# A change to a kernel

A Trainium2 kernel in raw Bass. Each change is traced through the code before it is run; then its result is given, and at the end why.

## The inputs

From the reference program:

~~~python
kernel_name = 'mk_lm_tower_d1_tok_ids512_r4_480511'
~~~

The reference program's inputs, by name, type and shape:

~~~text
x: int32 [32, 512]
L0_tok_emb_2: float32 [25000, 128]
L0_tok_emb_3: float32 [25000, 128]
L0_tok_emb_4: float32 [25000, 128]
L0_tok_proj_w: float32 [128, 384]
L0_tok_proj_b: float32 [128]
L0_attn_basis: float32 [128, 128]
L0_attn_q_coeffs: float32 [128, 128]
L0_attn_k_coeffs: float32 [128, 128]
L0_attn_v_coeffs: float32 [128, 128]
L0_attn_o_coeffs: float32 [128, 128]
L0_attn_decay_logit: float32 []
L0_attn_out_scale: float32 []
L0_ffn_w_gate: float32 [64, 128]
L0_ffn_w1: float32 [64, 64, 128]
L0_ffn_w2: float32 [64, 64, 128]
L0_ffn_w3: float32 [64, 64, 128]
L0_ffn_w_sg: float32 [256, 128]
L0_ffn_w_su: float32 [256, 128]
L0_ffn_w_sd: float32 [128, 256]
~~~

## The kernel

This version passes the check below. Parts that the changes do not touch are left out, as marked.

~~~python
from contextlib import ExitStack
import concourse.bass as bass
import numpy as np
from concourse import mybir
ALU = mybir.AluOpType
ACT = mybir.ActivationFunctionType
AX_X = mybir.AxisListType.X
F32 = mybir.dt.float32
F16 = mybir.dt.float16
I32 = mybir.dt.int32
U32 = mybir.dt.uint32
P = 128
SEQS, SEQ_LEN = 32, 512
CHUNKS = SEQ_LEN // P
VOCAB, BASE = 25000, 64.0
NGRAMS = 3
EXPERTS, INTER, TOP_K = 64, 64, 6
SHARED = 256 // P
POWERS = 2 * P + 1
EPS = 1e-5
HUGE = 3e38
E_NUMBER = float(np.e)
VALID = [(1, SEQ_LEN), (1, SEQ_LEN - 1), (2, SEQ_LEN - 1)]
GROUPS = (4, 8, 8, 8, 4)
FIRST = [sum(GROUPS[:g]) for g in range(len(GROUPS))]
GROUP_OF = [g for g, n in enumerate(GROUPS) for _ in range(n)]
LAST_OF = [FIRST[g] + GROUPS[g] - 1 for g in range(len(GROUPS))]
QUAD = 4
PAIRS = QUAD // 2
QUADS = [-(-(n * SEQ_LEN * TOP_K // P + EXPERTS - 1) // QUAD) for n in GROUPS]
QUAD0 = [sum(QUADS[:g]) for g in range(len(GROUPS) + 1)]
MAX_BLOCKS = max(QUADS) * QUAD
BLOCK_COLS = -(-MAX_BLOCKS // P)
CODE = float(2 ** 20 + 1)
SLOTS = 8
XN_RING, RANK_RING, RES_RING, ACC_RING, YG_RING = 4, 2, 2, 4, 8
X_RING, W_RING, Y_RING = 3, 4, 4
LAYOUTS = 2
BUFS = 3
ZERO_BLOCKS, ZERO_COLS = 64, 2 * QUAD * P
ZERO_PIECES = MAX_BLOCKS // ZERO_BLOCKS
def quads_in(t, fetches):
    if t >= SEQS + 2:
        return 5
    return 11 if fetches else 6
def rounds():
    dispatch, quads, combine = [], [], []
    next_q, next_c = 0, 0
    done_q = [0, 0]
    t = 0
    while next_c < SEQS:
        d = [t - 2] if 0 <= t - 2 < SEQS else []
        c = []
        if next_c < SEQS and done_q[-1] >= QUAD0[GROUP_OF[next_c] + 1]:
            c = [next_c]
        q = []
        got = next_c
        while len(q) < quads_in(t, bool(c)) and next_q < QUAD0[-1]:
            g = max(k for k in range(len(GROUPS)) if QUAD0[k] <= next_q)
            if t < LAST_OF[g] + (4 if g < 2 else 3) or (g >= BUFS and got <= LAST_OF[g - BUFS]):
                break
            q.append(next_q)
            next_q += 1
# ... lines 64 to 70 left out
def build(nc, x, emb, proj_t, rows, basis_t, coeff_t, wg_t, sg_t, su_t, sd_t, experts, x_dram, y_dram, out):
    ctx = ExitStack()
    with ctx:
        def sb(name, shape, dt=F32):
            return ctx.enter_context(nc.sbuf_tensor(name, shape, dt))
        def pb(name, shape, dt=F32):
            return ctx.enter_context(nc.psum_tensor(name, shape, dt))
        def sem(name):
            return ctx.enter_context(nc.semaphore(name))
# ... lines 80 to 86 left out
        ident = sb("ident", [P, P])
        ones16 = sb("ones16", [P, P], F16)
        before16 = sb("before16", [P, P], F16)
# ... lines 90 to 122 left out
        xn2 = sb("xn2", [P, XN_RING, CHUNKS, P])
# ... lines 124 to 132 left out
        total = sb("total", [P, CHUNKS])
        inv_total = sb("inv_total", [P, CHUNKS])
        mask16 = sb("mask16", [P, CHUNKS, EXPERTS], F16)
        seen16 = sb("seen16", [P, CHUNKS + 1, EXPERTS], F16)
        comb = sb("comb", [P, RANK_RING, CHUNKS, EXPERTS])
        rank = sb("rank", [P, RANK_RING, CHUNKS, EXPERTS])
        room = sb("room", [P, EXPERTS])
        room_code = sb("room_code", [P, EXPERTS])
        end_row = sb("end_row", [P, EXPERTS])
        old_row = sb("old_row", [P, EXPERTS])
        new_row = sb("new_row", [P, EXPERTS])
        step_row = sb("step_row", [P, EXPERTS])
        count_i = sb("count_i", [P, EXPERTS], I32)
# ... lines 146 to 158 left out
        place = sb("place", [P, CHUNKS, EXPERTS])
        in_new = sb("in_new", [P, CHUNKS, EXPERTS])
        place8 = sb("place8", [P, CHUNKS, 8])
        spent = sb("spent", [P, CHUNKS, TOP_K, EXPERTS], F16)
        idx = sb("idx", [P, SEQS, CHUNKS, TOP_K], U32)
        weight = sb("weight", [P, SEQS, CHUNKS, TOP_K])
        x_rows = sb("x_rows", [P, X_RING, QUAD, P])
# ... lines 166 to 174 left out
        ps_e = pb("ps_e", [P, SEQ_LEN])
        ps_x = pb("ps_x", [P, QUAD * P])
        ps_u = pb("ps_u", [P, QUAD * P])
        ps_y = [pb(f"ps_y{h}", [P, QUAD * P]) for h in range(2)]
        def chunked(t):
            return t[:, :].rearrange("p (c n) -> p c n", c=CHUNKS)
        early = y_got[:, :, :, :].rearrange("p a k d -> p (a k d)")
# ... lines 182 to 186 left out
        W = P + 3
        base = 9 * P + 3 * POWERS
        xf = early[:, base:base + 4 * W].rearrange("p (a t) -> p a t", a=4)
        tmp_f = early[:, base + 4 * W:base + 7 * W].rearrange("p (a t) -> p a t", a=3)
        id_f = h1[:, 0:NGRAMS, :]
        zeros = y_rows[:, :, :, :].rearrange("p a j d -> p (a j d)")
        s_xi = sem("s_xi")
        s_x = sem("s_x")
        s_small = sem("s_small")
# ... lines 196 to 245 left out
        s_mask = sem("s_mask")
        s_rank = sem("s_rank")
        s_laid = sem("s_laid")
        s_count_ps = sem("s_count_ps")
        s_owner = sem("s_owner")
        s_owner_row = [sem(f"s_owner_row{par}") for par in range(LAYOUTS)]
        s_idx = sem("s_idx")
        s_sent = [sem(f"s_sent{b}") for b in range(XN_RING)]
# ... lines 254 to 256 left out
        s_xc = sem("s_xc")
# ... lines 258 to 261 left out
        s_y = sem("s_y")
# ... lines 263 to 270 left out
        dispatch, quads, combine = rounds()
        ROUNDS = len(quads) + 3
# ... lines 273 to 276 left out
        def group_of_quad(q):
            return max(g for g in range(len(GROUPS)) if QUAD0[g] <= q)
# ... lines 279 to 299 left out
        def slot_ticks(t, slot):
            n = len(tick_plan[t])
            return tick_plan[t][n * slot // SLOTS:n * (slot + 1) // SLOTS]
        def sent_all(engine, g):
            for s in range(max(FIRST[g], LAST_OF[g] + 1 - XN_RING), LAST_OF[g] + 1):
                engine.wait_ge(s_sent[s % XN_RING], 16 * CHUNKS * TOP_K * (s // XN_RING + 1))
        def loads_of_x(g, engine):
            for q in range(QUAD0[g + 1] - X_RING, QUAD0[g + 1]):
                engine.wait_ge(s_x_load[q % X_RING], 16 * (q // X_RING + 1))
        def stores_of_y(g, engine):
            for q in range(QUAD0[g + 1] - Y_RING, QUAD0[g + 1]):
                engine.wait_ge(s_y_store[q % Y_RING], 16 * (q // Y_RING + 1))
        def combined_all(g, engine):
            for r in range(CHUNKS * (LAST_OF[g] + 1) - YG_RING, CHUNKS * (LAST_OF[g] + 1)):
# ... lines 314 to 402 left out
        def _(pool):
# ... lines 404 to 428 left out
            def send(s):
                g = GROUP_OF[s]
                if s == FIRST[g] and g >= BUFS:
                    loads_of_x(g - BUFS, pool)
                if s == FIRST[g] and g < BUFS:
                    pool.wait_ge(s_zeroed[g], 16 * ZERO_PIECES)
                pool.wait_ge(s_idx, s + 1)
                for c in range(CHUNKS):
                    for k in range(TOP_K):
                        pool.indirect_dma_start(x_dram[g % BUFS], bass.IndirectOffsetOnAxis(ap=idx[:, s, c, k:k + 1], axis=0),
                                                xn2[:, s % XN_RING, c, :], None).then_inc(s_sent[s % XN_RING], 16)
            def fetch(s, c):
                g = GROUP_OF[s]
# ... lines 442 to 452 left out
            pool.memset(ones16[:, :], 1.0).then_inc(s_const, 1)
            pool.memset(before16[:, :], 1.0).then_inc(s_const, 1)
            pool.wait_ge(s_const, 7)
            pool.affine_select(out=before16[:, :], in_=before16[:, :], compare_op=ALU.is_gt, fill=0.0,
                               base=0, pattern=[[1, P]], channel_multiplier=-1).then_inc(s_const, 1)
            pool.iota(block_no[:, :], [[1, BLOCK_COLS]], base=0, channel_multiplier=BLOCK_COLS).then_inc(s_const, 1)
            pool.wait_ge(s_power, 1)
            pool.affine_select(out=decay_mask, in_=decay_mask, compare_op=ALU.is_gt, fill=0.0,
                               base=0, pattern=[[-1, P]], channel_multiplier=1).then_inc(s_pow, 1)
            for t in range(ROUNDS):
                if t + 1 < SEQS:
                    embed(t + 1)
                for s in dispatch[t]:
                    send(s)
                for s in combine[t]:
                    for c in range(CHUNKS):
                        fetch(s, c)
        @block.scalar
        def _(act):
            def emb_out(s, n, ps):
                first, end = VALID[n]
                act.wait_ge(s_emb_ps, NGRAMS * s + n + 1)
                act.activation(emb_t[:, n, first:end], ps[:, first:end], ACT.Copy).then_inc(s_emb_act, 1)
            def turned(q):
                act.wait_ge(s_xc_ps, q + 1)
                act.activation(x_cols[:, q % 2, :], ps_x[:, :], ACT.Copy).then_inc(s_xc, 1)
            def up_gate(q):
                act.wait_ge(s_up_ps, q + 1)
                act.activation(gated[:, :], ps_u[:, 0:PAIRS * P], ACT.Silu).then_inc(s_gated, 1)
            def y_out(q):
# ... lines 483 to 485 left out
                elif q == 0:
                    for par in range(BUFS):
                        act.wait_ge(s_zeroed[par], 16 * ZERO_PIECES)
                for h in range(2):
                    act.activation(y_rows[:, q % Y_RING, h::2, :],
                                   ps_y[h][:, 0:PAIRS * P].rearrange("p (a d) -> p a d", a=PAIRS), ACT.Copy).then_inc(s_y, 1)
            act.wait_ge(s_ident, 3)
            for t in range(ROUNDS):
                a, b = t, t - 1
                for slot in range(SLOTS):
                    if a < SEQS:
                        if slot == 0:
                            emb_out(a, 0, ps_a)
                        if slot == 1:
# ... lines 500 to 528 left out
                            up_gate(u)
                        if y is not None:
                            y_out(y)
        @block.vector
        def _(dve):
            def modulo(dst, v, quotient, f, below_zero=False):
                dve.drain()
# ... lines 536 to 593 left out
            dve.tensor_copy(qk_w[:, :], ps_e[:, 0:P])
            dve.tensor_scalar(vo_w[:, :], ps_e[:, P:2 * P], scale[:, 0:1], None, ALU.mult).then_inc(s_av, 1)
            dve.memset(ones_e[:, :], 1.0)
            dve.wait_ge(s_const, 9)
            dve.tensor_copy(block_nf[:, :], block_no[:, :])
            dve.wait_ge(s_pow, 2)
            def layer_norm(dst, t, done):
# ... lines 601 to 626 left out
            def first_half(s, slot):
# ... lines 628 to 652 left out
                if slot == 7:
                    dve.wait_ge(s_h2_ps, s + 1)
                    dve.tensor_tensor(h2[:, s % 2, :, :], chunked(ps_b), h1[:, :, :], ALU.add).then_inc(s_h2, 1)
            def second_half(s, slot):
                ring = s % XN_RING
                if slot == 0:
                    if s >= XN_RING:
                        dve.wait_ge(s_sent[ring], 16 * CHUNKS * TOP_K * (s // XN_RING))
                    layer_norm(xn2[:, ring, :, :], h2[:, s % 2, :, :], s_xn2)
                if slot == 2:
                    dve.wait_ge(s_route_ps, s + 1)
                    dve.tensor_copy(logits[:, :, :], chunked(ps_e[:, 0:CHUNKS * EXPERTS])).then_inc(s_logits, 1)
                if slot in (3, 4):
                    m = slot - 3
                    dve.wait_ge(s_slin_ps, SHARED * s + m + 1)
                    dve.wait_ge(s_sgate, SHARED * s + m + 1)
                    dve.tensor_tensor(s_hid_t[:, m, :], s_gate_t[:, m, :], ps_e[:, :], ALU.mult).then_inc(s_shid, 1)
                if slot == 3:
                    for c in range(CHUNKS):
                        dve.max(top[:, c, :], logits[:, c, :])
                    dve.drain()
                    dve.tensor_tensor(expo[:, :, :], logits[:, :, :],
                                      top[:, :, 0:1].to_broadcast([P, CHUNKS, EXPERTS]), ALU.subtract).then_inc(s_shift, 1)
                    dve.memset(top[:, :, TOP_K:8], -HUGE)
                if slot == 4:
                    dve.drain()
                    for c in range(CHUNKS):
                        dve.match_replace(out=struck[:, c, :], in_to_replace=top[:, c, :], in_values=logits[:, c, :],
                                          imm_value=-HUGE)
                    dve.drain()
                    dve.tensor_tensor(mask16[:, :, :], struck[:, :, :], logits[:, :, :], ALU.not_equal)
                if slot == 5:
                    dve.wait_ge(s_sdown_ps, s + 1)
                    if s >= RES_RING:
                        dve.wait_ge(s_spill[s % RES_RING], 16 * (s // RES_RING))
                    dve.tensor_tensor(res[:, s % RES_RING, :, :], chunked(ps_d), h2[:, s % 2, :, :], ALU.add).then_inc(s_res, 1)
                    dve.memset(seen16[:, 0, :], 0.0)
                    for c in range(CHUNKS):
                        dve.drain()
                        last = dve.tensor_tensor(seen16[:, c + 1, :], seen16[:, c, :], mask16[:, c, :], ALU.add)
                    last.then_inc(s_mask, 1)
                    dve.wait_ge(s_exp, s + 1)
                    dve.tensor_tensor(struck[:, :, :], mask16[:, :, :], expo[:, :, :], ALU.mult)
                    dve.drain()
                    dve.tensor_reduce(total[:, :], struck[:, :, :], AX_X, ALU.add)
                    dve.drain()
                    dve.reciprocal(inv_total[:, :], total[:, :])
                    dve.drain()
                    dve.tensor_tensor(comb[:, s % RANK_RING, :, :], struck[:, :, :],
                                      inv_total[:, :, None].to_broadcast([P, CHUNKS, EXPERTS]), ALU.mult)
                if slot == 6:
                    dve.wait_ge(s_count_ps, s + 1)
                    dve.scalar_tensor_tensor(out=rank[:, s % RANK_RING, :, :], in0=chunked(ps_e[:, 0:CHUNKS * EXPERTS]), scalar=CODE,
                                             in1=mask16[:, :, :], op0=ALU.add, op1=ALU.mult).then_inc(s_rank, 1)
            def lay_out(s):
                g = GROUP_OF[s]
                if s == FIRST[g]:
                    dve.memset(room[:, :], 0.0)
                    dve.memset(end_row[:, :], 0.0)
                    dve.memset(given[:, :], 0.0)
                    dve.drain()
                dve.scalar_tensor_tensor(out=count_i[:, :], in0=ps_e[:, CHUNKS * EXPERTS:(CHUNKS + 1) * EXPERTS],
                                         scalar=float(P - 1), in1=room[:, :], op0=ALU.add, op1=ALU.subtract
                                         ).then_inc(s_laid, 1)
                dve.tensor_scalar(room_code[:, :], room[:, :], CODE, None, ALU.add)
                dve.tensor_tensor(old_row[:, :], end_row[:, :], room[:, :], ALU.subtract)
                dve.drain()
# ... lines 720 to 752 left out
            def find_places(s):
                shape = [P, CHUNKS, EXPERTS]
                ranked = rank[:, s % RANK_RING, :, :]
                dve.drain()
                dve.tensor_tensor(in_new[:, :, :], ranked, room_code[:, None, :].to_broadcast(shape), ALU.is_ge)
                dve.tensor_tensor(place[:, :, :], ranked, old_row[:, None, :].to_broadcast(shape), ALU.add)
                dve.drain()
                dve.tensor_tensor(in_new[:, :, :], in_new[:, :, :], step_row[:, None, :].to_broadcast(shape), ALU.mult)
                dve.drain()
                dve.tensor_tensor(place[:, :, :], place[:, :, :], in_new[:, :, :], ALU.add)
                dve.drain()
                for c in range(CHUNKS):
                    dve.max(place8[:, c, :], place[:, c, :])
                dve.drain()
                dve.tensor_scalar(idx[:, s, :, :], place8[:, :, 0:TOP_K], -CODE, None, ALU.add).then_inc(s_idx, 1)
            def find_weights(s, c):
                for k in range(TOP_K):
                    dve.scalar_tensor_tensor(out=spent[:, c, k, :], in0=place[:, c, :], scalar=place8[:, c, k:k + 1],
                                             in1=comb[:, s % RANK_RING, c, :], op0=ALU.is_equal, op1=ALU.mult,
                                             accum_out=weight[:, s, c, k:k + 1])
            def add_up(s, c):
                r = s * CHUNKS + c
                part = acc[:, s % ACC_RING, c, :]
                if c == 0:
                    dve.wait_ge(s_back[s % ACC_RING], 16 * (s // ACC_RING + 1))
                dve.wait_ge(s_y_got[r % YG_RING], 16 * TOP_K * (r // YG_RING + 1))
                for k in range(TOP_K):
                    dve.drain()
                    last = dve.scalar_tensor_tensor(out=part, in0=y_got[:, r % YG_RING, k, :], scalar=weight[:, s, c, k:k + 1],
                                                    in1=part, op0=ALU.mult, op1=ALU.add)
                last.then_inc(s_sum_chunk, 1)
                if c == CHUNKS - 1:
                    dve.drain()
                    dve.sem_inc(s_sum, 1)
# ... lines 787 to 789 left out
            for t in range(ROUNDS):
                a, b = t, t - 1
                for slot in range(SLOTS):
                    if 0 <= b < SEQS:
                        second_half(b, slot)
                    if a < SEQS:
                        first_half(a, slot)
                    if slot == 0:
                        for s in dispatch[t]:
                            find_places(s)
                    if slot % 2 == 1:
                        for s in dispatch[t]:
                            find_weights(s, slot // 2)
                    if slot % 2 == 1 and t:
                        for s in combine[t - 1]:
                            add_up(s, slot // 2)
# ... lines 806 to 811 left out
        def _(pe):
            def chunk(t, c):
                return t[:, c * P:(c + 1) * P]
# ... lines 815 to 886 left out
            def second_half(s, slot):
# ... lines 888 to 922 left out
                if slot == 6:
                    if s == 0:
                        pe.wait_ge(s_const, 8)
                    pe.wait_ge(s_mask, s + 1)
                    pe.matmul(ps_e[:, 0:CHUNKS * EXPERTS], before16[:, :], mask16[:, :, :], start=True, stop=False)
                    pe.matmul(ps_e[:, 0:CHUNKS * EXPERTS], ones16[:, :], seen16[:, 0:CHUNKS, :],
                              start=False, stop=True)
                    pe.matmul(ps_e[:, CHUNKS * EXPERTS:(CHUNKS + 1) * EXPERTS], ones16[:, :], seen16[:, CHUNKS, :],
                              start=True, stop=True).then_inc(s_count_ps, 1)
            def turn(q):
                pe.wait_ge(s_x_load[q % X_RING], 16 * (q // X_RING + 1))
                if q:
                    pe.wait_ge(s_xc, q)
                transposes(ps_x, [x_rows[:, q % X_RING, j, :] for j in range(QUAD)], s_xc_ps)
            def raise_(q):
                pe.wait_ge(s_xc, q + 1)
                pe.wait_ge(s_w_load[q % W_RING], 16 * QUAD * (q // W_RING + 1))
                if q:
                    pe.wait_ge(s_hid, q)
                for half in range(2):
                    for j in range(QUAD):
                        above = slice(INTER * (j % 2), INTER * (j % 2 + 1))
                        at = slice((half * PAIRS + j // 2) * P, (half * PAIRS + j // 2 + 1) * P)
                        last = pe.matmul(ps_u[above, at], w_exp[:, q % W_RING, j, half * INTER:(half + 1) * INTER],
                                         chunk(x_cols[:, q % 2, :], j), start=True, stop=True)
                last.then_inc(s_up_ps, 1)
            def lower(q):
                pe.wait_ge(s_hid, q + 1)
                if q:
                    pe.wait_ge(s_y, 2 * q)
                for j in range(QUAD):
                    above = slice(INTER * (j % 2), INTER * (j % 2 + 1))
                    last = pe.matmul(chunk(ps_y[j % 2], j // 2), chunk(hid[above, q % 2, :], j // 2),
                                     w_exp[above, q % W_RING, j, P:2 * P], start=True, stop=True)
                last.then_inc(s_y_ps, 1)
            for t in range(ROUNDS):
                a, b = t, t - 1
                for slot in range(SLOTS):
                    if a < SEQS:
                        first_half(a, slot)
                    if 0 <= b < SEQS:
                        second_half(b, slot)
                    for q, u, y in slot_ticks(t, slot):
                        if q is not None:
                            turn(q)
                        if u is not None:
                            raise_(u)
                        if y is not None:
                            lower(y)
def kernel(**inputs):
    import concourse.bacc as bacc
    from concourse.bass_utils import run_bass_kernel_spmd
    nc = bacc.Bacc("TRN2", target_bir_lowering=False, num_devices=1)
# ... lines 976 to 993 left out
    ap = {k: nc.dram_tensor(k, v.shape, mybir.dt.from_np(v.dtype), kind="ExternalInput").ap()
          for k, v in arrays.items()}
    out = nc.dram_tensor("out", (SEQS, SEQ_LEN, P), F32, kind="ExternalOutput").ap()
    x_dram = [nc.dram_tensor(f"x_dram{par}", (MAX_BLOCKS * P, P), F32, kind="Internal").ap() for par in range(BUFS)]
    y_dram = [nc.dram_tensor(f"y_dram{par}", (MAX_BLOCKS * P, P), F32, kind="Internal").ap() for par in range(BUFS)]
    build(nc, ap["x"], [ap["emb_2"], ap["emb_3"], ap["emb_4"]], ap["proj_t"], ap["rows"], ap["basis_t"],
          ap["coeff_t"], ap["wg_t"], ap["sg_t"], ap["su_t"], ap["sd_t"], ap["experts"],
# ... lines 1001 to 1003 left out
~~~

## The check

Each version is built for the chip and then run in the instruction-level simulator with its race detector on. The run must end, and the outputs must be finite and agree with the reference within bounds. A version can fail by a data race, a semaphore race, a deadlock, NaN or inf, wrong values, a read of memory that it has not written, or a refusal by the build. The simulator fills memory that was never written with NaN and refuses most reads of bytes that still belong to an earlier tile.

## Change 1, to the kernel above

~~~diff
--- before.py
+++ after.py
@@ -25,20 +25,39 @@
 FIRST = [sum(GROUPS[:g]) for g in range(len(GROUPS))]
 GROUP_OF = [g for g, n in enumerate(GROUPS) for _ in range(n)]
 LAST_OF = [FIRST[g] + GROUPS[g] - 1 for g in range(len(GROUPS))]
+SORTED = (9, 11, 13, 15, 17, 19, 20, 21, 22, 23, 24, 25, 27, 29)
+UNIT = 4
+CHUNK_ROWS = P * TOP_K + EXPERTS * (UNIT - 1)
+UNITS = CHUNK_ROWS // UNIT
+HALF = UNITS // 2
+HALVES = 2 * CHUNKS
+MIXED = [any(FIRST[g] <= s <= LAST_OF[g] for s in SORTED) for g in range(len(GROUPS))]
 QUAD = 4
 PAIRS = QUAD // 2
-QUADS = [-(-(n * SEQ_LEN * TOP_K // P + EXPERTS - 1) // QUAD) for n in GROUPS]
+def most_blocks(g):
+    if not MIXED[g]:
+        return GROUPS[g] * SEQ_LEN * TOP_K // P + EXPERTS - 1
+    rows = sum(CHUNKS * UNITS * UNIT if s in SORTED else SEQ_LEN * TOP_K + EXPERTS * (UNIT - 1)
+               for s in range(FIRST[g], LAST_OF[g] + 1))
+    return (rows + EXPERTS * (P - UNIT)) // P
+QUADS = [-(-most_blocks(g) // QUAD) for g in range(len(GROUPS))]
 QUAD0 = [sum(QUADS[:g]) for g in range(len(GROUPS) + 1)]
-MAX_BLOCKS = max(QUADS) * QUAD
+ZERO_BLOCKS = 64
+MAX_BLOCKS = -(-max(QUADS) * QUAD // ZERO_BLOCKS) * ZERO_BLOCKS
+SPARE_UNIT = MAX_BLOCKS * P // UNIT
+X_ROWS = MAX_BLOCKS * P + UNITS * UNIT
 BLOCK_COLS = -(-MAX_BLOCKS // P)
 CODE = float(2 ** 20 + 1)
 SLOTS = 8
 XN_RING, RANK_RING, RES_RING, ACC_RING, YG_RING = 4, 2, 2, 4, 8
 X_RING, W_RING, Y_RING = 3, 4, 4
+XS_RING = HALVES
 LAYOUTS = 2
 BUFS = 3
-ZERO_BLOCKS, ZERO_COLS = 64, 2 * QUAD * P
+ZERO_COLS = 2 * QUAD * P
 ZERO_PIECES = MAX_BLOCKS // ZERO_BLOCKS
+def sent_in(s):
+    return s + (3 if s in SORTED else 2)
 def quads_in(t, fetches):
     if t >= SEQS + 2:
         return 5
@@ -49,7 +68,7 @@
     done_q = [0, 0]
     t = 0
     while next_c < SEQS:
-        d = [t - 2] if 0 <= t - 2 < SEQS else []
+        d = [s for s in range(SEQS) if sent_in(s) == t]
         c = []
         if next_c < SEQS and done_q[-1] >= QUAD0[GROUP_OF[next_c] + 1]:
             c = [next_c]
@@ -57,7 +76,7 @@
         got = next_c
         while len(q) < quads_in(t, bool(c)) and next_q < QUAD0[-1]:
             g = max(k for k in range(len(GROUPS)) if QUAD0[k] <= next_q)
-            if t < LAST_OF[g] + (4 if g < 2 else 3) or (g >= BUFS and got <= LAST_OF[g - BUFS]):
+            if t < max(sent_in(s) for s in range(FIRST[g], LAST_OF[g] + 1)) + (2 if g < 2 else 1) or (g >= BUFS and got <= LAST_OF[g - BUFS]):
                 break
             q.append(next_q)
             next_q += 1
@@ -133,6 +152,34 @@
         total = sb("total", [P, CHUNKS])
         inv_total = sb("inv_total", [P, CHUNKS])
         mask16 = sb("mask16", [P, CHUNKS, EXPERTS], F16)
+        units_i = sb("units_i", [P, CHUNKS * EXPERTS], I32)
+        units = sb("units", [P, CHUNKS * EXPERTS])
+        units_hi = sb("units_hi", [P, CHUNKS * EXPERTS])
+        units_lo = sb("units_lo", [P, CHUNKS * EXPERTS])
+        units_pre = sb("units_pre", [P, CHUNKS + 1, EXPERTS])
+        not_first = sb("not_first", [P, CHUNKS * EXPERTS])
+        in_seq = sb("in_seq", [P, CHUNKS * EXPERTS])
+        in_chunk = sb("in_chunk", [P, CHUNKS * EXPERTS])
+        slot_of = sb("slot_of", [P, CHUNKS, EXPERTS])
+        old_unit = sb("old_unit", [P, EXPERTS])
+        room_unit = sb("room_unit", [P, EXPERTS])
+        step_unit = sb("step_unit", [P, EXPERTS])
+        from_unit = sb("from_unit", [P, CHUNKS * EXPERTS])
+        base_unit = sb("base_unit", [P, CHUNKS * EXPERTS])
+        goes_to = sb("goes_to", [P, CHUNKS * EXPERTS])
+        member = sb("member", [P, 2, CHUNKS, EXPERTS])
+        unit_at_i = sb("unit_at_i", [P, 2], I32)
+        unit_at = sb("unit_at", [P, 2])
+        spare_at = sb("spare_at", [P, 2])
+        target = sb("target", [P, 2, CHUNKS])
+        target_u = sb("target_u", [P, 2, CHUNKS, 2], U32)
+        pair_at = sb("pair_at", [EXPERTS, 2, SEQ_LEN], F16)
+        unit_of = sb("unit_of", [EXPERTS, 2, CHUNKS * UNITS], F16)
+        slot_no = sb("slot_no", [P, UNITS * UNIT], F16)
+        picks = sb("picks", [P, 2, UNIT, HALF])
+        x_sorted = sb("x_sorted", [HALF, XS_RING, UNIT * P])
+        rounded_i = sb("rounded_i", [P, EXPERTS], I32)
+        rounded = sb("rounded", [P, EXPERTS])
         seen16 = sb("seen16", [P, CHUNKS + 1, EXPERTS], F16)
         comb = sb("comb", [P, RANK_RING, CHUNKS, EXPERTS])
         rank = sb("rank", [P, RANK_RING, CHUNKS, EXPERTS])
@@ -159,7 +206,7 @@
         place = sb("place", [P, CHUNKS, EXPERTS])
         in_new = sb("in_new", [P, CHUNKS, EXPERTS])
         place8 = sb("place8", [P, CHUNKS, 8])
-        spent = sb("spent", [P, CHUNKS, TOP_K, EXPERTS], F16)
+        spent = sb("spent", [P, TOP_K, EXPERTS], F16)
         idx = sb("idx", [P, SEQS, CHUNKS, TOP_K], U32)
         weight = sb("weight", [P, SEQS, CHUNKS, TOP_K])
         x_rows = sb("x_rows", [P, X_RING, QUAD, P])
@@ -175,7 +222,8 @@
         ps_e = pb("ps_e", [P, SEQ_LEN])
         ps_x = pb("ps_x", [P, QUAD * P])
         ps_u = pb("ps_u", [P, QUAD * P])
-        ps_y = [pb(f"ps_y{h}", [P, QUAD * P]) for h in range(2)]
+        ps_c = pb("ps_c", [P, SEQ_LEN])
+        ps_y = [pb("ps_y", [P, QUAD * P]), ps_x]
         def chunked(t):
             return t[:, :].rearrange("p (c n) -> p c n", c=CHUNKS)
         early = y_got[:, :, :, :].rearrange("p a k d -> p (a k d)")
@@ -189,6 +237,7 @@
         xf = early[:, base:base + 4 * W].rearrange("p (a t) -> p a t", a=4)
         tmp_f = early[:, base + 4 * W:base + 7 * W].rearrange("p (a t) -> p a t", a=3)
         id_f = h1[:, 0:NGRAMS, :]
+        slot_no_i = picks[:, :, :, :].rearrange("p a i u -> p (a i u)").bitcast(I32)
         zeros = y_rows[:, :, :, :].rearrange("p a j d -> p (a j d)")
         s_xi = sem("s_xi")
         s_x = sem("s_x")
@@ -246,6 +295,18 @@
         s_mask = sem("s_mask")
         s_rank = sem("s_rank")
         s_laid = sem("s_laid")
+        s_slot_no = sem("s_slot_no")
+        s_unit_at = sem("s_unit_at")
+        s_slot_of = sem("s_slot_of")
+        s_member = sem("s_member")
+        s_target = sem("s_target")
+        s_turn_ps = sem("s_turn_ps")
+        s_turn = sem("s_turn")
+        s_picks_ps = sem("s_picks_ps")
+        s_picks = sem("s_picks")
+        s_sorted_ps = sem("s_sorted_ps")
+        s_sorted = sem("s_sorted")
+        s_unit_sent = [sem(f"s_unit_sent{b}") for b in range(XS_RING)]
         s_count_ps = sem("s_count_ps")
         s_owner = sem("s_owner")
         s_owner_row = [sem(f"s_owner_row{par}") for par in range(LAYOUTS)]
@@ -300,9 +361,23 @@
         def slot_ticks(t, slot):
             n = len(tick_plan[t])
             return tick_plan[t][n * slot // SLOTS:n * (slot + 1) // SLOTS]
+        def nth(s):
+            return sum(1 for u in SORTED if u < s)
+        def row_sent(engine, s):
+            n = sum(1 for v in range(s + 1) if v not in SORTED and v % XN_RING == s % XN_RING)
+            engine.wait_ge(s_sent[s % XN_RING], 16 * CHUNKS * TOP_K * n)
+        def units_sent(engine, s):
+            for b in range(XS_RING):
+                engine.wait_ge(s_unit_sent[b], 16 * (nth(s) + 1))
         def sent_all(engine, g):
-            for s in range(max(FIRST[g], LAST_OF[g] + 1 - XN_RING), LAST_OF[g] + 1):
-                engine.wait_ge(s_sent[s % XN_RING], 16 * CHUNKS * TOP_K * (s // XN_RING + 1))
+            by_rows = [s for s in range(FIRST[g], LAST_OF[g] + 1) if s not in SORTED]
+            by_units = [s for s in range(FIRST[g], LAST_OF[g] + 1) if s in SORTED]
+            for b in range(XN_RING):
+                last = [s for s in by_rows if s % XN_RING == b][-1:]
+                for s in last:
+                    row_sent(engine, s)
+            for s in by_units[-1:]:
+                units_sent(engine, s)
         def loads_of_x(g, engine):
             for q in range(QUAD0[g + 1] - X_RING, QUAD0[g + 1]):
                 engine.wait_ge(s_x_load[q % X_RING], 16 * (q // X_RING + 1))
@@ -433,6 +508,16 @@
                 if s == FIRST[g] and g < BUFS:
                     pool.wait_ge(s_zeroed[g], 16 * ZERO_PIECES)
                 pool.wait_ge(s_idx, s + 1)
+                if s in SORTED:
+                    for h in range(HALVES):
+                        pool.wait_ge(s_sorted, HALVES * nth(s) + h + 1)
+                        if h == 0:
+                            pool.wait_ge(s_target, nth(s) + 1)
+                        pool.indirect_dma_start(x_dram[g % BUFS].rearrange("(u i) d -> u (i d)", i=UNIT),
+                                                bass.IndirectOffsetOnAxis(ap=target_u[0:HALF, nth(s) % 2, h // 2, h % 2:h % 2 + 1],
+                                                                          axis=0),
+                                                x_sorted[:, h, :], None).then_inc(s_unit_sent[h], 16)
+                    return
                 for c in range(CHUNKS):
                     for k in range(TOP_K):
                         pool.indirect_dma_start(x_dram[g % BUFS], bass.IndirectOffsetOnAxis(ap=idx[:, s, c, k:k + 1], axis=0),
@@ -456,6 +541,8 @@
             pool.affine_select(out=before16[:, :], in_=before16[:, :], compare_op=ALU.is_gt, fill=0.0,
                                base=0, pattern=[[1, P]], channel_multiplier=-1).then_inc(s_const, 1)
             pool.iota(block_no[:, :], [[1, BLOCK_COLS]], base=0, channel_multiplier=BLOCK_COLS).then_inc(s_const, 1)
+            pool.iota(unit_at_i[:, :], [[HALF, 2]], base=0, channel_multiplier=1).then_inc(s_unit_at, 1)
+            pool.iota(slot_no_i, [[1, UNITS * UNIT]], base=1, channel_multiplier=0).then_inc(s_slot_no, 1)
             pool.wait_ge(s_power, 1)
             pool.affine_select(out=decay_mask, in_=decay_mask, compare_op=ALU.is_gt, fill=0.0,
                                base=0, pattern=[[-1, P]], channel_multiplier=1).then_inc(s_pow, 1)
@@ -463,10 +550,14 @@
                 if t + 1 < SEQS:
                     embed(t + 1)
                 for s in dispatch[t]:
-                    send(s)
+                    if s not in SORTED:
+                        send(s)
                 for s in combine[t]:
                     for c in range(CHUNKS):
                         fetch(s, c)
+                for s in dispatch[t]:
+                    if s in SORTED:
+                        send(s)
         @block.scalar
         def _(act):
             def emb_out(s, n, ps):
@@ -489,10 +580,29 @@
                 for h in range(2):
                     act.activation(y_rows[:, q % Y_RING, h::2, :],
                                    ps_y[h][:, 0:PAIRS * P].rearrange("p (a d) -> p a d", a=PAIRS), ACT.Copy).then_inc(s_y, 1)
+            def turn_out(s, part):
+                n = nth(s)
+                act.wait_ge(s_turn_ps, 3 * n + part + 1)
+                if n >= 2:
+                    act.wait_ge(s_picks_ps, HALVES * (n - 1))
+                if part == 0:
+                    act.activation(pair_at[:, n % 2, :], ps_c[0:EXPERTS, :], ACT.Copy).then_inc(s_turn, 1)
+                else:
+                    act.activation(unit_of[:, n % 2, (part - 1) * 2 * UNITS:part * 2 * UNITS], ps_c[0:EXPERTS, 0:2 * UNITS],
+                                   ACT.Copy).then_inc(s_turn, 1)
+            def sorted_rows(s, h):
+                n = HALVES * nth(s) + h
+                act.wait_ge(s_sorted_ps, n + 1)
+                if nth(s):
+                    act.wait_ge(s_unit_sent[h], 16 * nth(s))
+                act.activation(x_sorted[:, h, :], ps_c[0:HALF, :], ACT.Copy).then_inc(s_sorted, 1)
             act.wait_ge(s_ident, 3)
             for t in range(ROUNDS):
                 a, b = t, t - 1
                 for slot in range(SLOTS):
+                    for s in dispatch[t]:
+                        if s in SORTED:
+                            sorted_rows(s, slot)
                     if a < SEQS:
                         if slot == 0:
                             emb_out(a, 0, ps_a)
@@ -529,6 +639,8 @@
                             up_gate(u)
                         if y is not None:
                             y_out(y)
+                    if t - 2 in SORTED and slot in (2, 4, 6):
+                        turn_out(t - 2, slot // 2 - 1)
         @block.vector
         def _(dve):
             def modulo(dst, v, quotient, f, below_zero=False):
@@ -594,6 +706,17 @@
             dve.tensor_copy(qk_w[:, :], ps_e[:, 0:P])
             dve.tensor_scalar(vo_w[:, :], ps_e[:, P:2 * P], scale[:, 0:1], None, ALU.mult).then_inc(s_av, 1)
             dve.memset(ones_e[:, :], 1.0)
+            dve.memset(not_first[:, :], 1.0)
+            dve.drain()
+            for c in range(CHUNKS):
+                dve.memset(not_first[:, c * EXPERTS:c * EXPERTS + 1], 0.0)
+            dve.memset(units_pre[:, 0, :], 0.0)
+            dve.wait_ge(s_unit_at, 1)
+            dve.tensor_copy(unit_at[:, :], unit_at_i[:, :])
+            dve.drain()
+            dve.tensor_scalar(spare_at[:, :], unit_at[:, :], float(SPARE_UNIT), None, ALU.add)
+            dve.wait_ge(s_slot_no, 1)
+            dve.tensor_copy(slot_no[:, :], slot_no_i)
             dve.wait_ge(s_const, 9)
             dve.tensor_copy(block_nf[:, :], block_no[:, :])
             dve.wait_ge(s_pow, 2)
@@ -656,8 +779,10 @@
             def second_half(s, slot):
                 ring = s % XN_RING
                 if slot == 0:
-                    if s >= XN_RING:
-                        dve.wait_ge(s_sent[ring], 16 * CHUNKS * TOP_K * (s // XN_RING))
+                    if s - XN_RING in SORTED:
+                        dve.wait_ge(s_sorted_ps, HALVES * (nth(s - XN_RING) + 1))
+                    elif s >= XN_RING:
+                        row_sent(dve, s - XN_RING)
                     layer_norm(xn2[:, ring, :, :], h2[:, s % 2, :, :], s_xn2)
                 if slot == 2:
                     dve.wait_ge(s_route_ps, s + 1)
@@ -686,11 +811,15 @@
                     if s >= RES_RING:
                         dve.wait_ge(s_spill[s % RES_RING], 16 * (s // RES_RING))
                     dve.tensor_tensor(res[:, s % RES_RING, :, :], chunked(ps_d), h2[:, s % 2, :, :], ALU.add).then_inc(s_res, 1)
-                    dve.memset(seen16[:, 0, :], 0.0)
-                    for c in range(CHUNKS):
+                    if s in SORTED:
                         dve.drain()
-                        last = dve.tensor_tensor(seen16[:, c + 1, :], seen16[:, c, :], mask16[:, c, :], ALU.add)
-                    last.then_inc(s_mask, 1)
+                        dve.sem_inc(s_mask, 1)
+                    else:
+                        dve.memset(seen16[:, 0, :], 0.0)
+                        for c in range(CHUNKS):
+                            dve.drain()
+                            last = dve.tensor_tensor(seen16[:, c + 1, :], seen16[:, c, :], mask16[:, c, :], ALU.add)
+                        last.then_inc(s_mask, 1)
                     dve.wait_ge(s_exp, s + 1)
                     dve.tensor_tensor(struck[:, :, :], mask16[:, :, :], expo[:, :, :], ALU.mult)
                     dve.drain()
@@ -700,10 +829,87 @@
                     dve.drain()
                     dve.tensor_tensor(comb[:, s % RANK_RING, :, :], struck[:, :, :],
                                       inv_total[:, :, None].to_broadcast([P, CHUNKS, EXPERTS]), ALU.mult)
-                if slot == 6:
+                if slot == 6 and s in SORTED:
+                    count_units(s)
+                if slot == 6 and s not in SORTED:
                     dve.wait_ge(s_count_ps, s + 1)
                     dve.scalar_tensor_tensor(out=rank[:, s % RANK_RING, :, :], in0=chunked(ps_e[:, 0:CHUNKS * EXPERTS]), scalar=CODE,
                                              in1=mask16[:, :, :], op0=ALU.add, op1=ALU.mult).then_inc(s_rank, 1)
+            def by_chunk(t):
+                return t[:, :].rearrange("p (c e) -> p c e", c=CHUNKS)
+            def count_units(s):
+                before = ps_e[:, 0:CHUNKS * EXPERTS]
+                dve.wait_ge(s_count_ps, s + 1)
+                dve.tensor_scalar(units_i[:, :], ps_e[:, CHUNKS * EXPERTS:2 * CHUNKS * EXPERTS], float(UNIT - 1), None, ALU.add)
+                dve.drain()
+                dve.tensor_scalar(units_i[:, :], units_i[:, :], 2, None, ALU.arith_shift_right)
+                dve.drain()
+                dve.tensor_copy(units[:, :], units_i[:, :])
+                dve.drain()
+                dve.tensor_tensor_scan(units_hi[:, :], not_first[:, :], units[:, :], 0.0, ALU.mult, ALU.add)
+                for c in range(CHUNKS):
+                    dve.tensor_tensor(units_pre[:, c + 1, :], units_pre[:, c, :], by_chunk(units)[:, c, :], ALU.add)
+                    dve.drain()
+                dve.tensor_tensor(units_lo[:, :], units_hi[:, :], units[:, :], ALU.subtract)
+                dve.scalar_tensor_tensor(out=by_chunk(in_seq), in0=units_pre[:, 0:CHUNKS, :], scalar=float(UNIT),
+                                         in1=chunked(before), op0=ALU.mult, op1=ALU.add)
+                dve.drain()
+                dve.scalar_tensor_tensor(out=in_chunk[:, :], in0=units_lo[:, :], scalar=float(UNIT), in1=before,
+                                         op0=ALU.mult, op1=ALU.add)
+                dve.scalar_tensor_tensor(out=rank[:, s % RANK_RING, :, :], in0=by_chunk(in_seq), scalar=CODE,
+                                         in1=mask16[:, :, :], op0=ALU.add, op1=ALU.mult)
+                dve.drain()
+                dve.sem_inc(s_rank, 1)
+                if nth(s):
+                    dve.wait_ge(s_turn_ps, 3 * (nth(s) - 1) + 1)
+                dve.scalar_tensor_tensor(out=slot_of[:, :, :], in0=by_chunk(in_chunk), scalar=1.0, in1=mask16[:, :, :],
+                                         op0=ALU.add, op1=ALU.mult).then_inc(s_slot_of, 1)
+            def find_units(s):
+                n = nth(s)
+                shape = [P, CHUNKS, EXPERTS]
+                dve.drain()
+                dve.tensor_tensor(by_chunk(goes_to), by_chunk(units_lo), units_pre[:, 0:CHUNKS, :], ALU.subtract)
+                dve.tensor_scalar(old_unit[:, :], old_row[:, :], 1.0 / UNIT, -float(SPARE_UNIT), ALU.mult, ALU.add)
+                dve.tensor_scalar(room_unit[:, :], room_code[:, :], -CODE, 1.0 / UNIT, ALU.add, ALU.mult)
+                dve.tensor_scalar(step_unit[:, :], step_row[:, :], 1.0 / UNIT, None, ALU.mult)
+                dve.drain()
+                dve.tensor_tensor(by_chunk(from_unit), by_chunk(goes_to), room_unit[:, None, :].to_broadcast(shape), ALU.add)
+                dve.tensor_tensor(by_chunk(base_unit), old_unit[:, None, :].to_broadcast(shape), by_chunk(goes_to), ALU.subtract)
+                if n:
+                    dve.wait_ge(s_turn_ps, 3 * n)
+                for h in range(2):
+                    at = unit_at[:, h:h + 1]
+                    dve.drain()
+                    dve.tensor_scalar(goes_to[:, :], from_unit[:, :], at, None, ALU.is_le)
+                    dve.tensor_scalar(member[:, h, :, :], by_chunk(units_lo), at, None, ALU.is_le)
+                    dve.drain()
+                    dve.tensor_tensor(by_chunk(goes_to), by_chunk(goes_to), step_unit[:, None, :].to_broadcast(shape), ALU.mult)
+                    dve.scalar_tensor_tensor(out=member[:, h, :, :], in0=by_chunk(units_hi), scalar=at, in1=member[:, h, :, :],
+                                             op0=ALU.is_gt, op1=ALU.mult)
+                    dve.drain()
+                    dve.tensor_tensor(goes_to[:, :], goes_to[:, :], base_unit[:, :], ALU.add)
+                    dve.drain()
+                    dve.tensor_tensor(by_chunk(goes_to), by_chunk(goes_to), member[:, h, :, :], ALU.mult)
+                    dve.drain()
+                    dve.tensor_reduce(target[:, h, :], by_chunk(goes_to), AX_X, ALU.add)
+                dve.drain()
+                dve.sem_inc(s_member, 1)
+                if n >= 2:
+                    for b in range(XS_RING):
+                        dve.wait_ge(s_unit_sent[b], 16 * (n - 1))
+                for h in range(2):
+                    last = dve.tensor_scalar(target_u[:, n % 2, :, h], target[:, h, :], spare_at[:, h:h + 1], None, ALU.add)
+                last.then_inc(s_target, 1)
+            def pick(s, h):
+                n = HALVES * nth(s) + h
+                dve.wait_ge(s_picks_ps, n + 1)
+                if n >= 2:
+                    dve.wait_ge(s_sorted_ps, n - 1)
+                at = h % 2 * HALF * UNIT
+                dve.tensor_tensor(picks[:, n % 2, :, :].rearrange("p i u -> p u i"),
+                                  ps_c[:, 0:HALF * UNIT].rearrange("p (u i) -> p u i", i=UNIT),
+                                  slot_no[:, at:at + HALF * UNIT].rearrange("p (u i) -> p u i", i=UNIT),
+                                  ALU.is_equal).then_inc(s_picks, 1)
             def lay_out(s):
                 g = GROUP_OF[s]
                 if s == FIRST[g]:
@@ -711,9 +917,22 @@
                     dve.memset(end_row[:, :], 0.0)
                     dve.memset(given[:, :], 0.0)
                     dve.drain()
-                dve.scalar_tensor_tensor(out=count_i[:, :], in0=ps_e[:, CHUNKS * EXPERTS:(CHUNKS + 1) * EXPERTS],
-                                         scalar=float(P - 1), in1=room[:, :], op0=ALU.add, op1=ALU.subtract
-                                         ).then_inc(s_laid, 1)
+                if s in SORTED:
+                    dve.drain()
+                    dve.tensor_scalar(rounded[:, :], units_pre[:, CHUNKS, :], float(UNIT), None, ALU.mult)
+                elif MIXED[g]:
+                    dve.tensor_scalar(rounded_i[:, :], ps_e[:, CHUNKS * EXPERTS:(CHUNKS + 1) * EXPERTS], float(UNIT - 1), None,
+                                      ALU.add)
+                    dve.drain()
+                    dve.tensor_scalar(rounded_i[:, :], rounded_i[:, :], 2, 2, ALU.arith_shift_right, ALU.logical_shift_left)
+                    dve.drain()
+                    dve.tensor_copy(rounded[:, :], rounded_i[:, :])
+                else:
+                    dve.tensor_copy(rounded[:, :], ps_e[:, CHUNKS * EXPERTS:(CHUNKS + 1) * EXPERTS])
+                dve.drain()
+                dve.sem_inc(s_laid, 1)
+                dve.scalar_tensor_tensor(out=count_i[:, :], in0=rounded[:, :], scalar=float(P - 1), in1=room[:, :],
+                                         op0=ALU.add, op1=ALU.subtract)
                 dve.tensor_scalar(room_code[:, :], room[:, :], CODE, None, ALU.add)
                 dve.tensor_tensor(old_row[:, :], end_row[:, :], room[:, :], ALU.subtract)
                 dve.drain()
@@ -766,8 +985,9 @@
                 dve.drain()
                 dve.tensor_scalar(idx[:, s, :, :], place8[:, :, 0:TOP_K], -CODE, None, ALU.add).then_inc(s_idx, 1)
             def find_weights(s, c):
+                dve.drain()
                 for k in range(TOP_K):
-                    dve.scalar_tensor_tensor(out=spent[:, c, k, :], in0=place[:, c, :], scalar=place8[:, c, k:k + 1],
+                    dve.scalar_tensor_tensor(out=spent[:, k, :], in0=place[:, c, :], scalar=place8[:, c, k:k + 1],
                                              in1=comb[:, s % RANK_RING, c, :], op0=ALU.is_equal, op1=ALU.mult,
                                              accum_out=weight[:, s, c, k:k + 1])
             def add_up(s, c):
@@ -790,16 +1010,19 @@
             for t in range(ROUNDS):
                 a, b = t, t - 1
                 for slot in range(SLOTS):
+                    for s in dispatch[t]:
+                        if s in SORTED:
+                            pick(s, slot)
                     if 0 <= b < SEQS:
                         second_half(b, slot)
                     if a < SEQS:
                         first_half(a, slot)
-                    if slot == 0:
-                        for s in dispatch[t]:
-                            find_places(s)
-                    if slot % 2 == 1:
-                        for s in dispatch[t]:
-                            find_weights(s, slot // 2)
+                    if slot == 0 and 0 <= t - 2 < SEQS:
+                        find_places(t - 2)
+                    if slot == 1 and t - 2 in SORTED:
+                        find_units(t - 2)
+                    if slot % 2 == 1 and 0 <= t - 2 < SEQS:
+                        find_weights(t - 2, slot // 2)
                     if slot % 2 == 1 and t:
                         for s in combine[t - 1]:
                             add_up(s, slot // 2)
@@ -924,6 +1147,11 @@
                     if s == 0:
                         pe.wait_ge(s_const, 8)
                     pe.wait_ge(s_mask, s + 1)
+                    if s in SORTED:
+                        pe.matmul(ps_e[:, 0:CHUNKS * EXPERTS], before16[:, :], mask16[:, :, :], start=True, stop=True)
+                        pe.matmul(ps_e[:, CHUNKS * EXPERTS:2 * CHUNKS * EXPERTS], ones16[:, :], mask16[:, :, :],
+                                  start=True, stop=True).then_inc(s_count_ps, 1)
+                        return
                     pe.matmul(ps_e[:, 0:CHUNKS * EXPERTS], before16[:, :], mask16[:, :, :], start=True, stop=False)
                     pe.matmul(ps_e[:, 0:CHUNKS * EXPERTS], ones16[:, :], seen16[:, 0:CHUNKS, :],
                               start=False, stop=True)
@@ -933,6 +1161,8 @@
                 pe.wait_ge(s_x_load[q % X_RING], 16 * (q // X_RING + 1))
                 if q:
                     pe.wait_ge(s_xc, q)
+                if lowered:
+                    pe.wait_ge(s_y, 2 * lowered)
                 transposes(ps_x, [x_rows[:, q % X_RING, j, :] for j in range(QUAD)], s_xc_ps)
             def raise_(q):
                 pe.wait_ge(s_xc, q + 1)
@@ -948,6 +1178,7 @@
                 last.then_inc(s_up_ps, 1)
             def lower(q):
                 pe.wait_ge(s_hid, q + 1)
+                pe.wait_ge(s_xc, turned)
                 if q:
                     pe.wait_ge(s_y, 2 * q)
                 for j in range(QUAD):
@@ -955,20 +1186,63 @@
                     last = pe.matmul(chunk(ps_y[j % 2], j // 2), chunk(hid[above, q % 2, :], j // 2),
                                      w_exp[above, q % W_RING, j, P:2 * P], start=True, stop=True)
                 last.then_inc(s_y_ps, 1)
+            def bank_free(n):
+                if turns:
+                    pe.wait_ge(s_turn, turns)
+                if n:
+                    pe.wait_ge(s_sorted, n)
+            def turn_units(s, part):
+                bank_free(sorts)
+                if part == 0:
+                    pe.wait_ge(s_slot_of, nth(s) + 1)
+                    for c in range(CHUNKS):
+                        last = pe.transpose(chunk(ps_c, c)[0:EXPERTS, :], slot_of[:, c, :], ident[:, :])
+                else:
+                    pe.wait_ge(s_member, nth(s) + 1)
+                    for n in range(4):
+                        last = pe.transpose(ps_c[0:EXPERTS, n * HALF:(n + 1) * HALF],
+                                            member[0:HALF, n % 2, 2 * (part - 1) + n // 2, :], ident[0:HALF, 0:HALF])
+                last.then_inc(s_turn_ps, 1)
+            def pick(s, h):
+                n, ring, c = HALVES * nth(s) + h, nth(s) % 2, h // 2
+                bank_free(n)
+                units = unit_of[:, ring, h * HALF:(h + 1) * HALF]
+                pe.matmul(ps_c[:, 0:HALF * UNIT], pair_at[:, ring, c * P:(c + 1) * P],
+                          units[:, :, None].to_broadcast([EXPERTS, HALF, UNIT]), start=True, stop=True).then_inc(s_picks_ps, 1)
+            def sort(s, h):
+                n, c = HALVES * nth(s) + h, h // 2
+                pe.wait_ge(s_picks, n + 1)
+                for i in range(UNIT):
+                    last = pe.matmul(ps_c[0:HALF, i * P:(i + 1) * P], picks[:, n % 2, i, :], xn2[:, s % XN_RING, c, :],
+                                     start=True, stop=True)
+                last.then_inc(s_sorted_ps, 1)
+            turned, lowered = 0, 0
+            turns, sorts = 0, 0
             for t in range(ROUNDS):
                 a, b = t, t - 1
                 for slot in range(SLOTS):
+                    by_units = [s for s in dispatch[t] if s in SORTED]
+                    for s in by_units:
+                        pick(s, slot)
                     if a < SEQS:
                         first_half(a, slot)
+                    for s in by_units:
+                        sort(s, slot)
+                        sorts += 1
                     if 0 <= b < SEQS:
                         second_half(b, slot)
                     for q, u, y in slot_ticks(t, slot):
                         if q is not None:
                             turn(q)
+                            turned = q + 1
                         if u is not None:
                             raise_(u)
                         if y is not None:
                             lower(y)
+                            lowered = y + 1
+                    if t - 2 in SORTED and slot in (2, 4, 6):
+                        turn_units(t - 2, slot // 2 - 1)
+                        turns += 1
 def kernel(**inputs):
     import concourse.bacc as bacc
     from concourse.bass_utils import run_bass_kernel_spmd
@@ -994,7 +1268,7 @@
     ap = {k: nc.dram_tensor(k, v.shape, mybir.dt.from_np(v.dtype), kind="ExternalInput").ap()
           for k, v in arrays.items()}
     out = nc.dram_tensor("out", (SEQS, SEQ_LEN, P), F32, kind="ExternalOutput").ap()
-    x_dram = [nc.dram_tensor(f"x_dram{par}", (MAX_BLOCKS * P, P), F32, kind="Internal").ap() for par in range(BUFS)]
+    x_dram = [nc.dram_tensor(f"x_dram{par}", (X_ROWS, P), F32, kind="Internal").ap() for par in range(BUFS)]
     y_dram = [nc.dram_tensor(f"y_dram{par}", (MAX_BLOCKS * P, P), F32, kind="Internal").ap() for par in range(BUFS)]
     build(nc, ap["x"], [ap["emb_2"], ap["emb_3"], ap["emb_4"]], ap["proj_t"], ap["rows"], ap["basis_t"],
           ap["coeff_t"], ap["wg_t"], ap["sg_t"], ap["su_t"], ap["sd_t"], ap["experts"],
~~~

### Trace

1. Hunks in order.
 - Constants: SORTED, UNIT=4, CHUNK_ROWS=960, UNITS=240, HALF=120, HALVES=8; new QUADS, MAX_BLOCKS, SPARE_UNIT, X_ROWS, sent_in.
 - rounds(): dispatch at s+2 or s+3; new quad gate.
 - SBUF: about thirty buffers added, `spent` shrunk. PSUM: `ps_c` added, `ps_y[1]` is now `ps_x`. `slot_no_i` is a view of `picks`. Twelve semaphore names added.
 - Waits: row_sent, units_sent, sent_all.
 - Pool: unit scatter, two iotas, sorted sends after fetches.
 - ACT: turn_out, sorted_rows.
 - DVE: setup, ring wait, s_mask, count_units, find_units, pick, lay_out, find_weights, loop.
 - PE: count matmuls, ps_x waits, turn_units, pick, sort.
 - x_dram has X_ROWS rows.

2. Sizes. Group 0: 159 blocks, 40 quads. Group 1 (9, 11 sorted): 7680+19584+7936=35200, 275 blocks, 69 quads. Group 2: 36352, 284, 71 quads. Group 3: 38080, 297, 75 quads. Group 4: 21568, 168, 42 quads. MAX_BLOCKS=320, ZERO_PIECES=5, SPARE_UNIT=10240, X_ROWS=41920, or 10480 units. The largest spare unit is 10240+239=10479, in bounds. BLOCK_COLS goes from 2 to 3; the owner code is left out, so nothing is claimed of it.

3. Space. Eleven 1 KiB buffers, x_sorted 16 KiB, unit_of and picks 3840 B each, and the rest make about 42 KiB net. The total cannot be formed, as most buffers are left out. PSUM: ps_a, ps_b, ps_d, ps_e, ps_x, ps_u and the former two ps_y are eight banks if the left-out lines hold only those seen in use; one ps_y gives its place to ps_c, so the number is unchanged.

4. Do the counts come out right? For sorted s, PE writes before-counts per chunk in ps_e columns 0:256 and totals in 256:512, exactly the bank. `units_i` becomes (count+3)>>2. The scan with `not_first` zero at each chunk head gives the inclusive sum, and `units_lo` the exclusive one. `units_pre[c+1]` is the per-expert sum, drained each turn. in_seq = 4*units_pre+before, in_chunk = 4*units_lo+before. Each stt has one PSUM input, which the Trainium skill's PSUM page allows. The drain before `dve.sem_inc(s_rank, 1)` closes the last reads of ps_e.

5. Is the target unit the same place as idx? idx = in_seq+old_row, plus step_row when in_seq ≥ room. The unit gives unit_at - units_lo + units_pre + old_row/4, plus step/4 when `from_unit <= at`, i.e. units_lo-units_pre+room/4 ≤ unit. Same condition in units, provided room is a multiple of 4. Unsorted members of mixed groups round with `2, 2, arith_shift_right, logical_shift_left`, and blocks are 128 rows, so room stays aligned. SPARE_UNIT is subtracted in old_unit and added in `spare_at`; a unit without member gets 10240+unit. Values are small integers, exact in fp32.

6. Does sorting pick the right token? pair_at holds in_chunk+1 ≤ 960, exact in fp16. Columns of unit_of: part 1 transposes chunks 0 and 1, halves 0 and 1, 4*120=480 columns; part 2 starts at 480. pick reads h*120, where h=2c+half. Out is 128 x 480, compared with slot_no from h%2*480, 1-based by `base=1`. Empty units compare 0 with at least 1 and give zero rows. Sort writes 120 x 512, one bank. Every matmul is its own group, so first_mm clearing bits harms no sum.

7. Is ps_c ordered? First trip, s=9, t=12: pick waits s_turn 3. DVE waits s_picks_ps 1, reads, s_picks 1; sort waits s_picks 1; ACT waits s_sorted_ps 1, copies, s_sorted 1; slot 1 pick waits s_sorted 1. Middle trip s=21, t=24: turns of 22 in slots 2, 4, 6 wait for `sorts`, and slot 3's pick waits for `turns`. Last, s=29, n=104..111: same pattern. No two engines hold the bank together: closed by `bank_free`.

8. Rings. pair_at/unit_of n%2: `act.wait_ge(s_picks_ps, HALVES * (n - 1))` covers every pick of n-2. picks ring 2: DVE waits s_sorted_ps n-1. x_sorted[h]: ACT waits s_unit_sent[h] 16*nth. target_u ring 2: DVE waits 16*(n-1) on all eight. slot_of waits the first turn of the previous one, member waits 3*n. picks first holds the iota; s_slot_no orders DVE's copy, and pick comes later on DVE behind drains.

9. xn2 ring and s_sent. Ring 0 sends unsorted 0,4,8,12,16,28; second_half(20) waits row_sent(16), five batches. second_half(24) waits s_sorted_ps for 20. Before 28's increments begin, 16's were awaited, so no mixed batch meets a wait. Ring 1 has 1 and 5 only; second_half(9) waits for 5. Ring 2 likewise skips 22, with 18 awaited there. Unit semaphores: the next increment on h follows ACT's wait. Closed.

10. ps_x shared. turn waits s_xc q and s_y 2*lowered; lower waits s_xc turned and s_y 2*q. Both ACT readers are thus finished before PE overwrites. ACT's tick must do turned(q) before y_out; that line is left out, but up_gate then y_out is printed in tick order.

11. Deadlock? Slot order: PE pick, first_half, sort; DVE pick first; ACT sorted_rows first. ACT waits for PE's sort, behind PE first_half of the same slot. A cycle needs first_half to want ACT work of the same slot; those lines are partly left out. DVE find_units at t=24 (s=22) waits for the sends of 20 at t=23, which need ACT of t=23. No cycle in printed lines. Quad loads: group 1 starts no earlier than 16, sends end at 14; group 2's gate is 23, but 69 quads at 6 or 11 a round push it later.

12. lay_out: `s_laid` follows a drain after the last ps_e read; count_i comes from rounded. units_pre of s is still there, since the next count_units is at slot 6 of the following round. `spent` reuse has a drain first.

13. Do scatters overlap? Within one DMA, targets are distinct, which the Trainium skill's DMA page demands of scatter indices. Across chunks, h=1 and h=3 both send empty units near 216..239 to the same spare units, and pool puts no wait between them. Both write zeros, and no load reads the spare rows. By the DMA page nothing orders these writes, so a detector resolving actual rows could report them. The passing kernel's 24 open scatters per sequence into one x_dram show that whole-tensor overlap is not reported, but their rows are disjoint. This stays possible, not certain.

14. Weighing: values, rings and banks close. The riskiest new access is the PE/DVE/ACT sharing of ps_c, closed by `bank_free` and `pe.wait_ge(s_picks, n + 1)`. Remaining risks are the unordered spare-unit writes first, then the hidden same-slot ordering in first_half. The forecast is a pass.

Verdict before the run: it passes the check (chance of passing: 70 in 100).

### Result

The version failed with a data race.

~~~text
RaceCondition: Single-core race (core 0)
WRITE(x_dram1) without proper synchronization with prior op WRITE(x_dram1) that updates s_unit_sent1 to 16, but this WRITE only waited on s_unit_sent1 >= 0. Both are SDMA packets (numbered per (queue, engine) ring, over the whole run, in the order their producers registered them): prior is packet #409 on SWDGE queue 0 (qPoolDynamic) engine 12; current is packet #411 on SWDGE queue 0 (qPoolDynamic) engine 13: different SDMA engines of one queue, and nothing but a waited semaphore orders packets across engines. Remedy: wait the earlier DMA's semaphore before issuing the later one, or keep every  [cut]
Prior Instruction I-20075 :  PL DMACopy out=[dt.float32@x_dram1_set:[[512, 10480], [1, 512]]] in=[dt.float32@x_sorted_set+512:[[4096, 120], [1, 512]], dt.uint32@target_u_set+1:[[16, 120], [1, 1]], R[Pool_last_index_20073]] queue=qPoolDynamic mode=Copy oob_is_err=True cce_op=AluOpType.bypass single_packet=False ant_dge_precooked=False  update:S[s_unit_sent1]+=16
Current Instruction I-20083 :  PL DMACopy out=[dt.float32@x_dram1_set:[[512, 10480], [1, 512]]] in=[dt.float32@x_sorted_set+1536:[[4096, 120], [1, 512]], dt.uint32@target_u_set+3:[[16, 120], [1, 1]], R[Pool_last_index_20081]] queue=qPoolDynamic mode=Copy oob_is_err=True cce_op=AluOpType.bypass single_packet=False ant_dge_precooked=False  update:S[s_unit_sent3]+=16
~~~

## Trying a fix

Step 13 found this: packets #409 and #411 on engines 12 and 13 come from h=1 (`s_unit_sent1`) and h=3 (`s_unit_sent3`), both writing shared spare units of x_dram1. Each chunk needs its own spare range; the ACT wait already orders later reuse by the same h.

~~~diff
--- before.py
+++ after.py
@@ -46,5 +46,5 @@
 MAX_BLOCKS = -(-max(QUADS) * QUAD // ZERO_BLOCKS) * ZERO_BLOCKS
 SPARE_UNIT = MAX_BLOCKS * P // UNIT
-X_ROWS = MAX_BLOCKS * P + UNITS * UNIT
+X_ROWS = MAX_BLOCKS * P + CHUNKS * UNITS * UNIT
 BLOCK_COLS = -(-MAX_BLOCKS // P)
 CODE = float(2 ** 20 + 1)
@@ -875,5 +875,7 @@
                 dve.drain()
                 dve.tensor_tensor(by_chunk(from_unit), by_chunk(goes_to), room_unit[:, None, :].to_broadcast(shape), ALU.add)
-                dve.tensor_tensor(by_chunk(base_unit), old_unit[:, None, :].to_broadcast(shape), by_chunk(goes_to), ALU.subtract)
+                for c in range(CHUNKS):
+                    dve.scalar_tensor_tensor(out=by_chunk(base_unit)[:, c, :], in0=old_unit[:, :], scalar=-float(c * UNITS),
+                                             in1=by_chunk(goes_to)[:, c, :], op0=ALU.add, op1=ALU.subtract)
                 if n:
                     dve.wait_ge(s_turn_ps, 3 * n)
@@ -898,6 +900,7 @@
                     for b in range(XS_RING):
                         dve.wait_ge(s_unit_sent[b], 16 * (n - 1))
-                for h in range(2):
-                    last = dve.tensor_scalar(target_u[:, n % 2, :, h], target[:, h, :], spare_at[:, h:h + 1], None, ALU.add)
+                for c in range(CHUNKS):
+                    last = dve.scalar_tensor_tensor(out=target_u[:, n % 2, c, :], in0=target[:, :, c], scalar=float(c * UNITS),
+                                                    in1=spare_at[:, :], op0=ALU.add, op1=ALU.add)
                 last.then_inc(s_target, 1)
             def pick(s, h):
~~~

Empty units of chunk c go to 10240 + 240c + unit, at most 11199, and X_ROWS gives 11200 units. Members subtract 240c in `base_unit` and get it back in `target_u`, so real targets stay. No SBUF or semaphore is added. Equal h of a later sequence is ordered through ACT's `s_unit_sent` wait and `s_sorted`. The race hit the first sorted sequence, so a later deadlock or value fault may still be hidden. Chance of passing: 73 in 100.

The patched version passed the check.

The pass confirms that no race is left at the spare units and that the changed indices agree with the reference; the patched version was not run on a chip. This cures the fault: the scatters stay unwaited, with separate rows. It gives up 2880 more rows in each `x_dram` and a few more DVE instructions. "Each chunk needs its own spare range" is too strong, as a completion wait would also order the writes.

## Why change 1 failed

An empty unit has every `member` entry zero, so `target` is zero and the changed `target_u` line leaves only `SPARE_UNIT` + `unit_at`, which has no chunk term. The rule is that two DMAs that may write one row need a waited completion between them. Before the change every scatter used `idx`, with its own row in the group for each token and choice, so none was needed between scatters of one group.

On a chip (not run) harm is unlikely: `picks` is zero for empty units, so both writes carry zeros, into rows above every block. Only the checker objects.

The trace in hindsight. Step 13 reached the exact place, naming h=1 and h=3, and then left it as "possible, not certain"; step 14 forecast a pass. What the step did not give is the count that makes this the ordinary case. A chunk uses at least 768/4 = 192 of its 240 units, and all 240 only if all 64 expert counts leave remainder 1 modulo 4. Any two chunks short of 240 units share unit 239, so ordinary counts suffice, on the first sorted sequence.

The step also weighed the older scatters and said itself that their rows are disjoint: their passing is no evidence that shared rows are tolerated. That both writes carry zeros is no defence either, since a race check judges order and not values. The patched version passes with the same waits once the rows are separate, which fits a checker that resolves rows.

One detail needs correction. "pool puts no wait between them" overlooks `pool.wait_ge(s_sorted, HALVES * nth(s) + h + 1)`, which does stand there but covers ACT's copy, not the earlier scatter. The range "near 216..239" fits evenly spread remainders; the empties can begin as early as 192. The sizes in step 2 and the ring counts in step 9 recount correctly.

To carry over. When a scatter sends padding entries to spare rows, work out the spare index for every DMA that can be in flight together. If two share a row with no completion wait between them, count it as a race under this checker even when both write zeros.
